# A change to a kernel

A Trainium2 kernel in raw Bass. Each change is traced through the code before it is run; then its result is given, and at the end why.

## The inputs

From the reference program:

~~~python
kernel_name = 'mk_xattn_seq_d4_seqx_r8_687a22'
~~~

The reference program's inputs, by name, type and shape:

~~~text
x: float32 [4, 256, 256]
ctx_2048: float32 [4, 64, 256]
mask_BxS2_ik0: int32 [4, 64]
mask_BxS2_bf1: bool [4, 64]
L0_xattn_q_w: float32 [256, 256]
L0_xattn_q_b: float32 [256]
L0_xattn_kv_w: float32 [256, 512]
L0_xattn_kv_b: float32 [512]
L0_xattn_out_w: float32 [256, 256]
L0_xattn_out_b: float32 [256]
L0_xattn_postnorm_w: float32 [256]
L0_xattn_mlp_w1: float32 [256, 1024]
L0_xattn_mlp_b1: float32 [1024]
L0_xattn_mlp_w2: float32 [1024, 256]
L0_xattn_mlp_b2: float32 [256]
L1_xattn_ln1_scale: float32 [256]
L1_xattn_ln1_offset: float32 [256]
L1_xattn_wq1: float32 [256, 2048]
L1_xattn_bq1: float32 [2048]
L1_xattn_wk1: float32 [256, 2048]
L1_xattn_bk1: float32 [2048]
L1_xattn_wv1: float32 [256, 2048]
L1_xattn_bv1: float32 [2048]
L1_xattn_wo1: float32 [2048, 256]
L1_xattn_bo1: float32 [256]
L1_xattn_bias_k1: float32 [1, 1, 16, 128]
L1_xattn_bias_v1: float32 [1, 1, 16, 128]
L1_xattn_ln2_scale: float32 [256]
L1_xattn_ln2_offset: float32 [256]
L1_xattn_wq2: float32 [256, 2048]
L1_xattn_bq2: float32 [2048]
L1_xattn_wk2: float32 [256, 2048]
L1_xattn_bk2: float32 [2048]
L1_xattn_wv2: float32 [256, 2048]
L1_xattn_bv2: float32 [2048]
L1_xattn_wo2: float32 [2048, 256]
L1_xattn_bo2: float32 [256]
L1_xattn_bias_k2: float32 [1, 1, 16, 128]
L1_xattn_bias_v2: float32 [1, 1, 16, 128]
L1_xattn_ln_mlp_scale: float32 [256]
L1_xattn_ln_mlp_offset: float32 [256]
L1_xattn_w_fc1: float32 [256, 1024]
L1_xattn_b_fc1: float32 [1024]
L1_xattn_w_fc2: float32 [1024, 256]
L1_xattn_b_fc2: float32 [256]
L2_xattn_ln1_w: float32 [256]
L2_xattn_ln1_b: float32 [256]
L2_xattn_q_w: float32 [256, 256]
L2_xattn_q_b: float32 [256]
L2_xattn_k_w: float32 [256, 256]
L2_xattn_k_b: float32 [256]
L2_xattn_v_w: float32 [256, 256]
L2_xattn_v_b: float32 [256]
L2_xattn_cproj_w: float32 [256, 256]
L2_xattn_cproj_b: float32 [256]
L2_xattn_ln2_w: float32 [256]
L2_xattn_ln2_b: float32 [256]
L2_xattn_fc_w: float32 [256, 1024]
L2_xattn_fc_b: float32 [1024]
L2_xattn_proj_w: float32 [1024, 256]
L2_xattn_proj_b: float32 [256]
L3_xattn_ln1_scale: float32 [256]
L3_xattn_ln1_offset: float32 [256]
L3_xattn_wq1: float32 [256, 2048]
L3_xattn_bq1: float32 [2048]
L3_xattn_wk1: float32 [256, 2048]
L3_xattn_bk1: float32 [2048]
L3_xattn_wv1: float32 [256, 2048]
L3_xattn_bv1: float32 [2048]
L3_xattn_wo1: float32 [2048, 256]
L3_xattn_bo1: float32 [256]
L3_xattn_bias_k1: float32 [1, 1, 16, 128]
L3_xattn_bias_v1: float32 [1, 1, 16, 128]
L3_xattn_ln2_scale: float32 [256]
L3_xattn_ln2_offset: float32 [256]
L3_xattn_wq2: float32 [256, 2048]
L3_xattn_bq2: float32 [2048]
L3_xattn_wk2: float32 [256, 2048]
L3_xattn_bk2: float32 [2048]
L3_xattn_wv2: float32 [256, 2048]
L3_xattn_bv2: float32 [2048]
L3_xattn_wo2: float32 [2048, 256]
L3_xattn_bo2: float32 [256]
L3_xattn_bias_k2: float32 [1, 1, 16, 128]
L3_xattn_bias_v2: float32 [1, 1, 16, 128]
L3_xattn_ln_mlp_scale: float32 [256]
L3_xattn_ln_mlp_offset: float32 [256]
L3_xattn_w_fc1: float32 [256, 1024]
L3_xattn_b_fc1: float32 [1024]
L3_xattn_w_fc2: float32 [1024, 256]
L3_xattn_b_fc2: float32 [256]
~~~

## The kernel

This version passes the check below. Parts that the changes do not touch are left out, as marked.

~~~python
import numpy as np
from contextlib import ExitStack
import concourse.bass as bass
from concourse import mybir
F32 = mybir.dt.float32
F32R = mybir.dt.float32r
I32 = mybir.dt.int32
U8 = mybir.dt.uint8
ACT = mybir.ActivationFunctionType
ALU = mybir.AluOpType
AX = mybir.AxisListType
P = 128
D = 256
DH = D // P
B = 4
S = 256
C = 64
TOK = B * S
TILES = TOK // P
H = 16
PAIRS = H // 2
HD = 16
HK = 128
F = 1024
FT = F // P
KEYS0 = S + C
MASKED = -1.0e30
WIDTH = 4 * D + 1
RING = 4
WO = 3 * D + 1
VT0 = 5
ATTN = [("L1", 1), ("L1", 2), ("L3", 1), ("L3", 2)]
COLS = {}
def _col(name, n):
    COLS[name] = (sum(w for _, w in COLS.values()), n)
# ... lines 36 to 55 left out
NCOLS = sum(w for _, w in COLS.values())
ROWS = ["L0_out_b", "L0_mlp_b2", "L1_b_fc2", "L2_cproj_b", "L2_proj_b", "L3_b_fc2"]
UPDATES = [("L0", TILES), ("M0", B), ("T0", TILES), ("T1", TILES), ("M1", B),
           ("L2", TILES), ("M2", B), ("T2", TILES), ("T3", TILES), ("M3", B)]
def rows_before(phase):
    n = 0
    for name, k in UPDATES:
        if name == phase:
            return n
        n += k
    return n
def norms_before(phase):
    n = 0
    for name, k in UPDATES[1:]:
        if name == phase:
            return n
        n += k
    return n
def build(nc, t):
    ctx = ExitStack()
    with ctx:
        def sb(name, shape, dt=F32):
            return ctx.enter_context(nc.sbuf_tensor(name, shape, dt))
        def sem(name):
            return ctx.enter_context(nc.semaphore(name))
# ... lines 81 to 97 left out
        def overlay(name, shape, dt):
            with nc.sbuf_tensor(name, shape, dt) as tile:
                return tile
        arena_r = overlay("arena_r", [P, 16384], F32R)
        arena = sb("arena", [P, 16384])
        A = arena[:, 0:8192].rearrange("p (d g r s k) -> p d g r s k", d=DH, g=2, r=PAIRS, s=4)
        VW = arena[:, 8192:16384].rearrange("p (b r n) -> p b r n", b=B, r=PAIRS)
        oT0 = arena[:, 0:2 * 2 * DH * P].rearrange("p (k u d n) -> p k u d n", k=2, u=2, d=DH)
        kinT = arena[:, 2048:4608].rearrange("p (d b n) -> p d b n", d=DH, b=B)
        w0 = arena[:, 4608:5632].rearrange("p (w d n) -> p w d n", w=2, d=DH)
        V0 = arena[:, 5632:10752].rearrange("p (b t r c) -> p b t r c", b=B, t=VT0, r=PAIRS)
        vw0 = arena[:, 10752:11264].rearrange("p (d r e c) -> p d r e c", d=DH, r=PAIRS, e=2)
        ow0 = arena[:, 11264:11776].rearrange("p (d n) -> p d n", d=DH)
        prob0 = arena[:, 11776:11776 + 4 * 2 * KEYS0].rearrange("p (k n) -> p k n", k=4)
        x0 = arena[:, 14336:16384].rearrange("p (t n) -> p t n", t=TILES)
        HL = sb("HL", [P, DH, 2, KEYS0 + S], F32R)
        first_r = overlay("first_r", [P, 2 * 4 * KEYS0], F32R)
        late_slots = overlay("late_slots", [P, 2 * 4 * KEYS0 + 3 * VT0 * P], F32)
        K0 = first_r[:, :].rearrange("p (m j n) -> p m j n", m=2, j=4)
        PN = H * C + H
        prob = sb("prob", [P, 2, PN])
        wq = sb("wq", [P, 2, 2, D], F32R)
        VT = sb("VT", [P, 2, B * C])
        u = sb("u", [P, 2, D])
        vpart = sb("vpart", [P, 2, D])
        KC = arena[:, 9728:11776].rearrange("p (m b n) -> p m b n", m=4, b=B)
        VC = arena[:, 11776:12800].rearrange("p (b r e c) -> p b r e c", b=B, r=PAIRS, e=2)
# ... lines 125 to 144 left out
        KT = split_a[:, 0:4 * B * C].rearrange("p (k c n) -> p k c n", k=2, c=2)
# ... lines 146 to 154 left out
        sq = sb("sq", [P, D + 1])
        pT_all = sb("pT_all", [P, 4 * VT0 * P])
        pT = pT_all[:, 0:2 * 8 * P].rearrange("p (k c n) -> p k c n", k=2, c=8)
        early_slots = pT_all[:, :].rearrange("p (k n) -> p k n", k=4)
        def pT0(n):
            k = n % 8
            if k < 4:
                return early_slots[:, k, :]
            if k == 4:
                return arena[:, 1024:1024 + VT0 * P]
            at = 2 * 4 * KEYS0 + (k - 5) * VT0 * P
            return late_slots[:, at:at + VT0 * P]
        mx = sb("mx", [P, 2, H])
        mx2 = sb("mx2", [P, 2, H])
# ... lines 169 to 177 left out
        ps = ctx.enter_context(nc.psum_tensor("ps", [P, 8, 512], F32))
        spare_k = nc.dram_tensor("spare_k", (B, 2, 2, P, KEYS0), F32).ap()
        spare_q = nc.dram_tensor("spare_q", (B, 2, 2, P, S), F32).ap()
# ... lines 181 to 198 left out
        proj_dve = sem("proj_dve")
        s0_ps = sem("s0_ps")
        nb_ready = sem("nb_ready")
        p0_ready = sem("p0_ready")
        hl_out = [sem(f"hl_out{i}") for i in range(2)]
        in_k0 = [sem(f"in_k0_{i}") for i in range(2)]
        in_q0 = [sem(f"in_q0_{i}") for i in range(2)]
        q0_set = sem("q0_set")
        row_set = sem("row_set")
        w0_scaled = sem("w0_scaled")
        base_ps = sem("base_ps")
        base_copied = sem("base_copied")
        hl_ready = sem("hl_ready")
        v0_ps = sem("v0_ps")
        v0_ready = sem("v0_ready")
        pv0_ps = sem("pv0_ps")
        o0_ready = sem("o0_ready")
        rinv0_ready = sem("rinv0_ready")
        w0_pool = sem("w0_pool")
        t0_ps = sem("t0_ps")
        pt0_ready = sem("pt0_ready")
        ctx_step = sem("ctx_step")
        wk_step = sem("wk_step")
        wk_split = sem("wk_split")
        kv_ps = sem("kv_ps")
        k_ready = sem("k_ready")
        k_rest = sem("k_rest")
        v_ready = sem("v_ready")
        g_ready = sem("g_ready")
        u_ready = sem("u_ready")
        wq_ready = sem("wq_ready")
        vpart_ready = sem("vpart_ready")
        vacc_ready = sem("vacc_ready")
        crow_ps = sem("crow_ps")
        crow_ready = sem("crow_ready")
        a_ps = sem("a_ps")
        a_act = sem("a_act")
        vw_ps = sem("vw_ps")
        vw_act = sem("vw_act")
        vw_dve = sem("vw_dve")
        z_ready = sem("z_ready")
        zT_ps = sem("zT_ps")
        h_ready = sem("h_ready")
        s_ps = sem("s_ps")
        s_used = sem("s_used")
        s_half = sem("s_half")
        mx2_ready = sem("mx2_ready")
        sub_half = sem("sub_half")
        e_half = sem("e_half")
        p_half = sem("p_half")
        e_ready = sem("e_ready")
        rinv_ready = sem("rinv_ready")
        p_ready = sem("p_ready")
        pT_ps = sem("pT_ps")
        pT_act = sem("pT_act")
        o_ps = sem("o_ps")
        rows_done = sem("rows_done")
        kc_clear = sem("kc_clear")
        q_ps = sem("q_ps")
        q_ready = sem("q_ready")
        pv_ps = sem("pv_ps")
        oT_ready = sem("oT_ready")
        var_ready = sem("var_ready")
        rstd_ready = sem("rstd_ready")
        zm_ready = sem("zm_ready")
        zmT_ps = sem("zmT_ps")
        hm_ready = sem("hm_ready")
        hH_step = sem("hH_step")
        hs_ready = sem("hs_ready")
        w_step = sem("w_step")
        w_split = sem("w_split")
        hidL_ready = sem("hidL_ready")
        f1_ps = sem("f1_ps")
        hid_ready = sem("hid_ready")
        f2_ps = sem("f2_ps")
        dve_step = sem("dve_step")
        def col(name, i=0, n=1):
            at = COLS[name][0] + i
            return cols[:, at:at + n]
        PASSES = ((0, 0), (0, 1), (1, 0))
        HALF = H // 2 * C
        def up_slot(l, b, f):
            if b == 0 and l > 0:
                bank, half = (((0, 4, 5, 6) if l == 2 else (0, 1, 2, 5))[f // 2], f % 2)
            else:
                bank, half = f // 2, f % 2
            return ps[:, bank, half * 256:(half + 1) * 256]
        TURN_M = ((7, 7), (7, 7), (4, 7), (7, 7))
        SCORES = ((0, 1), (2, 5))
        def turn_bank(l, b):
            return TURN_M[l][b] if b < 2 else 4
        JOBS = [("kc", m) for m in range(4)] + [("vc", b) for b in range(B)]
        NJ = len(JOBS)
        def step0(n):
            return n // 16, 4 * (n // 8 % 2) + n % 4, n // 4 % 2
        def base0_out(t):
            bank = 7 - t if t < 4 else 7
            return ps[:, bank, 0:S] if t % 2 else ps[:, bank, 0:KEYS0]
        def v0_out(b, j):
            if j < 2:
                return ps[:, 7 if b else 3, 256 * j:256 * j + 256]
            return ps[:, 7 if b else 2, 0:P]
        block = ctx.enter_context(nc.Block())
        SEQ = (0, 1, 3, 4)
        @block.sync
        def _(sp):
            sp.dma_start(w0, t["w0"]).then_inc(in_base, 16)
            sp.dma_start(kinT[:, :, 0, :], t["kinT"][:, :, 0, :]).then_inc(in_base, 16)
            sp.dma_start(cols[:, :], t["cols"]).then_inc(in_vec, 16)
            sp.dma_start(mask_i[:, :], t["mask_i"]).then_inc(in_vec, 16)
            sp.dma_start(mask_u[:, :], t["mask_u"]).then_inc(in_vec, 16)
            sp.dma_start(bo[:, :, :], t["bo"]).then_inc(in_vec, 16)
            sp.dma_start(arena[:, 10752:11264].rearrange("p (d n) -> p d n", d=DH), t["vw0"]).then_inc(in_vw0, 16)
            def load_mlp(l):
                if l > 0:
                    sp.wait_ge(rows_done, rows_before(f"M{l - 1}") + B)
                sp.dma_start(w1[:, :, :], t["w1"][l]).then_inc(in_w1, 16)
                sp.dma_start(w2[:, :, :], t["w2"][l]).then_inc(in_w2, 16)
            def load_keys(a):
                if a >= 2:
                    sp.wait_ge(wq_ready, (a - 1) * H)
                sp.dma_start(lnb[:, a % 2, :, 0:D], t["lnb"][a]).then_inc(in_ln, 16)
                for h in range(H):
                    n = a * H + h
                    if n >= RING:
                        sp.wait_ge(vw_ps, n - RING + 1)
                        sp.wait_ge(vpart_ready, n - RING + 1)
                    sp.dma_start(ring[:, n % RING, :], t["heads"][a, h]).then_inc(in_ring[n % RING], 16)
            def spread0(b, m):
                q = 2 * b + m
                for w, (spare, at) in enumerate(((spare_k, slice(0, KEYS0)), (spare_q, slice(KEYS0, KEYS0 + S)))):
                    sp.wait_ge(hl_ready, 2 * q + w + 1)
                    sp.dma_start(spare[b, m].rearrange("c p n -> p c n"), HL[:, m, :, at].bitcast(F32))\
                        .then_inc(hl_out[w], 16)
                if b >= 1:
                    sp.wait_ge(s0_ps, 16 * (b - 1) + 8 * m + 8)
                if q == 0:
                    sp.wait_ge(mask_ready, 1)
                    sp.wait_ge(row_set, 32)
                sp.dma_start(K0[96:97, m, :, 0:C].bitcast(F32),
                             mask0[96:97, b * C:(b + 1) * C].bitcast(F32).unsqueeze(1).broadcast_to([1, 4, C]))\
                    .then_inc(in_k0[m], 16)
                sp.wait_ge(hl_out[0], 16 * (q + 1))
                for block, part in enumerate((0, 1, 0)):
                    sp.dma_start(K0[32 * block:32 * block + 32, m, :, :].bitcast(F32),
                                 spare_k[b, m, part].rearrange("(j q) n -> q j n", j=4)).then_inc(in_k0[m], 16)
                sp.wait_ge(hl_out[1], 16 * (q + 1))
                for block, part in enumerate((0, 0, 1)):
                    for e in range(2):
                        at = 32 * block + 16 * e
                        sp.dma_start(Q0[at:at + 16, m, :, e, :].bitcast(F32),
                                     spare_q[b, m, part].rearrange("(j e q) n -> e q j n", j=4, e=2)[e])\
                            .then_inc(in_q0[m], 16)
            sp.wait_ge(q0_set, 1)
            sp.dma_start(K0[96:97, :, :, :].bitcast(F32).rearrange("p m j n -> p (m j n)"),
                         first_q[0:1, 0:2 * 4 * KEYS0].bitcast(F32)).then_inc(row_set, 16)
            sp.wait_ge(pool_set, 1)
            sp.dma_start(first_q[96:97, :].bitcast(F32).rearrange("p (k n) -> p k n", n=P),
                         ones[96:97, :].unsqueeze(1).broadcast_to([1, 32, P])).then_inc(row_set, 16)
            spread0(0, 0)
            sp.dma_start(kinT[:, :, 1:B, :], t["kinT"][:, :, 1:B, :]).then_inc(in_kin, 16)
            spread0(0, 1)
            sp.dma_start(ctxT[:, :, :, :], t["ctxT"]).then_inc(in_w0, 16)
            sp.dma_start(ow0, t["ow0"]).then_inc(in_w0, 16)
            sp.dma_start(x[:, :, :], t["x"]).then_inc(in_w0, 16)
            sp.dma_start(brow[:, :, :], t["brow"]).then_inc(in_w0, 16)
            load_mlp(0)
            for b in range(1, B):
                spread0(b, 0)
                spread0(b, 1)
            sp.wait_ge(s0_ps, TILES * PAIRS)
            load_keys(0)
            load_mlp(1)
            load_keys(1)
            sp.wait_ge(vw_ps, 2 * H)
            sp.wait_ge(vpart_ready, 2 * H)
            sp.dma_start(wp2, t["wp2"]).then_inc(in_l2, 16)
            sp.dma_start(vw2, t["vw2"]).then_inc(in_l2, 16)
            sp.wait_ge(rows_done, rows_before("M1"))
            sp.dma_start(ctxD, t["ctxD"]).then_inc(in_l2, 16)
            load_mlp(2)
            sp.wait_ge(rows_done, rows_before("M2"))
            load_keys(2)
            load_mlp(3)
            load_keys(3)
            for b in range(B):
                sp.wait_ge(rows_done, rows_before("M3") + b + 1)
                sp.dma_start(t["out"][b], x[:, 2 * b:2 * b + 2, :]).then_inc(stored, 16)
            sp.wait_ge(stored, 16 * B)
        @block.gpsimd
        def _(pool):
# ... lines 390 to 406 left out
            def add_row(dst, n, name):
                g.tensor_tensor(dst[:, n, :], x[:, n, :], brow[:, ROWS.index(name), :], ALU.add).then_inc(xb_ready, 1)
            pool.wait_ge(in_vec, 64)
            def split_key(n):
                k, slot = n % 2, n % RING
                pool.wait_ge(in_ring[slot], 16 * (n // RING + 1))
                if n >= 2:
                    pool.wait_ge(kv_ps, n - 1)
                g.tensor_copy(wkH[:, k, :], ring[:, slot, 0:D]).then_inc(wk_step, 1)
                pool.wait_ge(wk_step, n + 1)
                g.tensor_tensor(ring_r[:, slot, 0:D], ring[:, slot, 0:D], wkH[:, k, :].bitcast(F32), ALU.subtract)\
                    .then_inc(wk_split, 1)
# ... lines 419 to 456 left out
            def power(phase, i, width):
                n, k = norms_before(phase) + i, i % 2
                pool.wait_ge(var_ready, n + 1)
                g.tensor_tensor(rstd[:, k, 0:width], var[:, k, 0:width], neg_half[:, 0:width], ALU.pow)\
                    .then_inc(rstd_ready, 1)
# ... lines 462 to 480 left out
            def first_norms(a):
                power(f"T{a}", 0, 1)
                power(f"T{a}", 1, 1)
# ... lines 484 to 560 left out
        def _(pe):
# ... lines 562 to 576 left out
            def turn_m(l, b):
                n, k = l * B + b, b % 2
                pe.wait_ge(zm_ready, n + 1)
                if b >= 1:
                    pe.wait_ge(hm_ready, n)
                for d in range(DH):
                    for u in range(2):
                        at = d * 256 + u * P
                        last = nc.tensor.transpose(ps[:, turn_bank(l, b), at:at + P],
                                                   z[:, k, u, d * P:(d + 1) * P], ident[:, :])
                last.then_inc(zmT_ps, 1)
# ... lines 588 to 621 left out
            def attend0():
                N = TILES * PAIRS
                def base(t):
                    b, m, w = t // 4, t // 2 % 2, t % 2
                    if t == 1:
                        pe.wait_ge(w0_scaled, 1)
                    for d in range(DH):
                        last = mm(base0_out(t), w0[:, w, d, m * P:(m + 1) * P], kinT[:, d, b, C * w:KEYS0],
                                  start=(d == 0), stop=(d == 1))
                    last.then_inc(base_ps, 1)
# ... lines 632 to 660 left out
                def turn(n):
                    pe.wait_ge(w0_pool, n + 1)
                    if n == 0:
                        pe.wait_ge(hl_ready, 4)
                    else:
                        pe.wait_ge(pt0_ready, n)
                    for c in range(VT0):
                        last = nc.tensor.transpose(ps[:, 4 + c // 4, (c % 4) * P:(c % 4 + 1) * P],
                                                   prob0[:, n % 4, c * P:(c + 1) * P], ident[:, :])
                    last.then_inc(t0_ps, 1)
                def values(n, chunks):
                    if chunks[0] == 0:
                        pe.wait_ge(pt0_ready, n + 4)
                        if n % 16 == 0:
                            pe.wait_ge(v0_ready, 3 * (n // 16) + 3)
                        if n % 8 == 0 and n > 0:
                            pe.wait_ge(o0_ready, n // 8)
                    for c in chunks:
                        for i in range(n, n + 4):
                            b, r, u = step0(i)
                            at = slice(32 * (r % 4), 32 * (r % 4) + 32)
                            last = mm(ps[at, 6, u * P:(u + 1) * P], V0[:, b, c, r, :], pT0(i)[:, c * P:(c + 1) * P],
                                      start=(c == 0), stop=(c == VT0 - 1))
                    if chunks[-1] == VT0 - 1:
                        last.then_inc(pv0_ps, 1)
                def output(g):
                    if g == 0:
                        pe.wait_ge(in_w0, 16 * 4)
                    pe.wait_ge(o0_ready, 2 * (g // 2 + 1))
                    bank = 6 if g == TILES - 2 else 7
                    for d in range(DH):
                        last = mm(ps[:, bank, 256:512], oT0[:, g // 2 % 2, g % 2, d, :], ow0[:, d, :],
                                  start=(d == 0), stop=(d == 1))
                    last.then_inc(o_ps, 1)
                def aside(step, b):
                    more = b + 1 < B
                    t = 4 * (b + 1)
                    if step == 0 and more:
                        pe.wait_ge(in_kin, 16)
                        pe.wait_ge(v0_ready, 3 * b + 3)
                        base(t)
                    elif step == 2 and more:
                        pe.wait_ge(hl_ready, t + 1)
                        base(t + 1)
                    elif step == 5 and b >= 1:
                        if more:
                            pe.wait_ge(hl_ready, t + 2)
                        output(2 * (b - 1))
                    elif step == 6 and b >= 1:
                        pe.wait_ge(rows_done, 2 * (b - 1) + 1)
                        output(2 * (b - 1) + 1)
                    elif step == 8 and more:
                        if b >= 1:
                            pe.wait_ge(rows_done, 2 * b)
                        else:
                            pe.wait_ge(hl_ready, t + 2)
                        base(t + 2)
                    elif step == 10 and more:
                        pe.wait_ge(hl_ready, t + 3)
                        base(t + 3)
                    elif step == 12 and more:
                        pe.wait_ge(hl_ready, t + 4)
                        values_of(b + 1, 0)
                    elif step == 13 and more:
                        values_of(b + 1, 1)
                    elif step == 14 and more:
                        pe.wait_ge(v0_ready, 3 * (b + 1) + 2)
                        values_of(b + 1, 2)
                CHUNKS = {3: (3, 0, 2), 4: (3, 2, 5), 7: (7, 0, 2), 9: (7, 2, 5), 11: (11, 0, 3), 12: (11, 3, 4),
# ... lines 730 to 736 left out
                for i in range(N + 4):
# ... lines 738 to 741 left out
                    if i == N + 3:
                        values(N - 4, range(VT0))
                    elif i >= 7 and i % 16 in CHUNKS:
                        start, first, end = CHUNKS[i % 16]
# ... lines 746 to 779 left out
            def turn_z(tile, n):
                k, at = tile % 2, 256 if tile == 1 else 0
                pe.wait_ge(z_ready, n + 1)
                if n >= 1 and tile != 1:
                    pe.wait_ge(h_ready, n)
                for d in range(DH):
                    last = nc.tensor.transpose(ps[:, 7, at + d * P:at + (d + 1) * P],
                                               z[:, k, 0, d * P:(d + 1) * P], ident[:, :])
                last.then_inc(zT_ps, 1)
# ... lines 789 to 822 left out
                def constant_row():
                    pe.wait_ge(vacc_ready, H * (a + 1))
                    mm(ps[:, 6, 0:D], ones[:, :], vacc[:, :], start=True, stop=False)
                    mm(ps[:, 6, 0:D], ones[0:1, :], bo[:, a, :], start=False, stop=True).then_inc(crow_ps, 1)
# ... lines 827 to 842 left out
                def turn_p(g):
                    n, k = base + g, g % 2
                    pe.wait_ge(p_ready, 8 * a + g + 1)
                    pe.wait_ge(p_half, 8 * a + g + 1)
                    if n >= 1:
                        pe.wait_ge(pT_act, n)
                    for c in range(PAIRS):
                        last = nc.tensor.transpose(ps[:, 3 + c // 4, (c % 4) * P:(c % 4 + 1) * P],
                                                   prob[:, k, c * P:(c + 1) * P], ident[:, :])
                    last.then_inc(pT_ps, 1)
                def output(g):
                    n, k, b = base + g, g % 2, g // 2
                    pe.wait_ge(pT_act, n + 1)
                    if g == 0:
                        pe.wait_ge(crow_ready, a + 1)
                    else:
                        pe.wait_ge(rows_done, rows_before(f"T{a}") + g)
                    for c in range(PAIRS):
                        last = mm(ps[:, 6, 0:D], pT[:, k, c, :], VW[:, b, c, :], start=(c == 0), stop=(c == PAIRS - 1))
                    last.then_inc(o_ps, 1)
# ... lines 863 to 899 left out
                def queries(g):
                    pe.wait_ge(h_ready, base + g + 1)
                    if g >= 1:
                        pe.wait_ge(q_ready, g)
                    for m in range(4):
                        for d in range(DH):
                            last = mm(ps[:, 4, m * P:(m + 1) * P], wp2[:, d, m * P:(m + 1) * P], hT[:, g % 2, d, 0:P],
                                      start=(d == 0), stop=(d == 1))
                    last.then_inc(q_ps, 1)
                def scores(g):
                    k, b = g % 2, g // 2
                    pe.wait_ge(q_ready, g + 1)
                    if g >= 1:
                        pe.wait_ge(s_used, base + g)
                    for m in range(4):
                        for s in range(2):
                            at = slice(C * s, C * s + C)
                            last = mm(ps[:, s, m * P:(m + 1) * P], qT2[at, k, m, :], KC[at, m, b, :], start=True, stop=True)
                    last.then_inc(s_ps, 1)
                def turn_p(g):
                    n, k = base + g, g % 2
                    pe.wait_ge(e_ready, n + 1)
                    pe.wait_ge(pT_act, n)
                    for c in range(PAIRS):
                        last = nc.tensor.transpose(ps[:, 5 + c // 4, (c % 4) * P:(c % 4 + 1) * P],
                                                   prob[:, k, c * P:(c + 1) * P], ident[:, :])
                    last.then_inc(pT_ps, 1)
# ... lines 927 to 940 left out
                def output(g):
                    pe.wait_ge(oT_ready, g + 1)
                    if g >= 1:
                        pe.wait_ge(rows_done, rows_before("L2") + g)
                    for d in range(DH):
                        last = mm(ps[:, 3, 0:D], oT[:, g % 2, d, :], vw2[:, 1, d, :], start=(d == 0), stop=(d == 1))
                    last.then_inc(o_ps, 1)
                def turn_z2(g):
                    if g >= 1:
                        pe.wait_ge(h_ready, base + g)
                    pe.wait_ge(z_ready, base + g + 1)
                    for d in range(DH):
                        last = nc.tensor.transpose(ps[:, 7, d * P:(d + 1) * P],
                                                   z[:, g % 2, 0, d * P:(d + 1) * P], ident[:, :])
                    last.then_inc(zT_ps, 1)
# ... lines 956 to 969 left out
                    if i == TILES - 1:
                        turn_m(2, 0)
                    elif i == TILES:
                        turn_m(2, 1)
                        pe.wait_ge(s_used, base + TILES)
                        up(2, 0, range(0, 4))
                    if 1 <= i <= TILES:
                        values(i - 1)
                    if i == TILES + 1:
                        up(2, 0, range(4, FT))
                        output(TILES - 1)
            def mlp(l):
                base = l * B
                for i in range(1, B + 1):
                    if i == 1 and l == 2:
                        up(l, i, range(0, 6))
                        pe.wait_ge(rows_done, rows_before(f"M{l}"))
                        up(l, i, range(6, FT))
                    elif i < B:
                        up(l, i, range(FT))
                    elif l % 2 == 0:
                        pe.wait_ge(hid_ready, (base + B - 1) * FT + 4)
                        heads_kv(l, 0)
                        heads_kv(l, 1)
                    if i == 1:
                        pe.wait_ge(rows_done, rows_before(f"M{l}"))
                    down(l, i - 1)
            pe.wait_ge(in_base, 32)
            attend0()
            mlp(0)
            keys(0, 0)
            tokens(0, 0)
            keys(1, 1)
            tokens(1, 1)
            mlp(1)
            attend2(2)
            mlp(2)
            keys(2, 3)
            tokens(2, 3)
            keys(3, 4)
            tokens(3, 4)
            mlp(3)
        def job_out(eng, copy, n):
            kind, i = JOBS[n]
            o = ps[:, n % 7, :]
            if kind == "kc":
                c = COLS["L2_k_b"][0] + i
                for j in range(4):
                    at = slice(32 * j, 32 * j + 32)
                    last = copy(KC[at, i, :, j % 2 * C:(j % 2 + 1) * C], o[at, 0:B * C].rearrange("p (b n) -> p b n", b=B),
                                cols[at, c:c + 1])
                return last
            ov = o[:, 0:D].rearrange("p (r e c) -> p r e c", r=PAIRS, e=2)
            copy(VC[0:C, i, :, 0, 0:HD], ov[0:C, :, 0, :], None)
            return copy(VC[C:P, i, :, 1, 0:HD], ov[C:P, :, 1, :], None)
        @block.scalar
        def _(act):
            a_ = nc.scalar.activation
            def copy(out, in_, bias):
                if bias is None:
                    return a_(out, in_, ACT.Copy)
                return a_(out, in_, ACT.Identity, bias=bias)
            act.wait_ge(pool_set, 1)
            a_(mx2[:, 0, 0:1], ones[:, 0:1], ACT.Exp)
            act.wait_ge(in_vec, 64)
            def base0(t):
                m, w = t // 2 % 2, t % 2
                b, at = t // 4, slice(KEYS0, KEYS0 + S) if w else slice(0, KEYS0)
                act.wait_ge(base_ps, t + 1)
                if b >= 1:
                    act.wait_ge(hl_out[w], 16 * (2 * (b - 1) + m + 1))
                if t == 1:
                    act.wait_ge(w0_scaled, 2)
                a_(HL[:, m, 0, at], base0_out(t), ACT.Identity,
                   bias=qb0[:, m:m + 1] if w else col("L0_k_b", m)).then_inc(base_copied, 1)
            def values_of0(b, j):
                act.wait_ge(v0_ps, 3 * b + max(j, 1) + 1)
                o = v0_out(b, j)
                if j < 2:
                    last = a_(V0[:, b, 3 * j:3 * j + 2, :, HD * j:HD * j + HD],
                              o.rearrange("p (t r c) -> p t r c", t=2, r=PAIRS), ACT.Copy)
                else:
                    a_(V0[0:C, b, 2, :, 0:HD], o[0:C, 0:P].rearrange("p (r c) -> p r c", r=PAIRS), ACT.Copy)
                    last = a_(V0[C:P, b, 2, :, HD:2 * HD], o[C:P, 0:P].rearrange("p (r c) -> p r c", r=PAIRS), ACT.Copy)
                last.then_inc(v0_ready, 1)
            def exp0(n):
                act.wait_ge(nb_ready, n + 1)
                if n >= 2:
                    act.wait_ge(rinv0_ready, n - 1)
                if n >= 4:
                    act.wait_ge(t0_ps, n - 3)
                for e in range(2):
                    last = a_(prob0[:, n % 4, e * KEYS0:(e + 1) * KEYS0], ps[:, 2 * (n % 2) + e, 0:KEYS0], ACT.Exp,
                              bias=nb[:, n % 2, e:e + 1], scale=-1.0, accum_out=sm[:, n % 2, e:e + 1])
                last.then_inc(p0_ready, 1)
            def values0(half):
                b, d = half // 2, half % 2
                act.wait_ge(pv0_ps, 2 * (half + 1))
                if b >= 2 and d == 0:
                    act.wait_ge(o_ps, 2 * (b - 1))
                a_(oT0[:, b % 2, :, d, :], ps[:, 6, 0:2 * P].rearrange("p (u n) -> p u n", u=2), ACT.Identity,
                   bias=col("L0_v_b", d)).then_inc(o0_ready, 1)
            MLP = (("L0_postnorm_w", "zero", "L0_mlp_b1", ACT.Gelu_apprx_tanh),
                   ("L1_ln_mlp_scale", "L1_ln_mlp_offset", "L1_b_fc1", ACT.Gelu),
                   ("L2_ln2_w", "L2_ln2_b", "L2_fc_b", ACT.Gelu_apprx_tanh),
                   ("L3_ln_mlp_scale", "L3_ln_mlp_offset", "L3_b_fc1", ACT.Gelu))
            def turned_m(l, b):
                n, k = l * B + b, b % 2
                scale, offset, _, _ = MLP[l]
                act.wait_ge(zmT_ps, n + 1)
                for dst in (hT, hH):
                    for d in range(DH):
                        last = a_(dst[:, k, d, :], ps[:, turn_bank(l, b), d * 256:(d + 1) * 256], ACT.Identity,
                                  scale=col(scale, d), bias=col(offset, d))
                last.then_inc(hm_ready, 1)
            def gelus(l, b, fs):
                n = l * B + b
                _, _, bias, gelu = MLP[l]
                for f in fs:
                    if f % 2 == 0:
                        act.wait_ge(f1_ps, n * FT + f + 2)
                    a_(hidH[:, b % 2, f, :], up_slot(l, b, f), gelu, bias=col(bias, f))
                    a_(hid[:, (b + 1) % 2, f, :], up_slot(l, b, f), gelu, bias=col(bias, f)).then_inc(hid_ready, 1)
                    if f == FT // 2 - 1 and 1 <= b < B - 1:
                        turned_m(l, b + 1)
            N = TILES * PAIRS
            for t in range(4):
                base0(t)
            act.wait_ge(consts_ready, 1)
            for j in range(3):
                values_of0(0, j)
            for i in range(N + 4):
                step, b = i % 16, i // 16
                if i < N:
                    exp0(i)
                if b + 1 < B:
                    if step in (0, 2, 8, 10):
                        base0(4 * (b + 1) + (0, 2, 8, 10).index(step))
                    elif step == 13:
                        values_of0(b + 1, 0)
                        values_of0(b + 1, 1)
                    elif step == 14:
                        values_of0(b + 1, 2)
                if i == N - 1:
                    turned_m(0, 0)
                elif i == N + 1:
                    gelus(0, 0, range(0, 4))
                    turned_m(0, 1)
                elif i == N + 2:
                    gelus(0, 0, range(4, FT))
                if i >= 12 and i % 16 in (13, 4):
                    values0((i - 12) // 8)
                elif i == N + 3:
                    values0(TILES - 1)
            def plus_one(n):
                at = 256 if n % TILES == 1 else 0
                act.wait_ge(zT_ps, n + (2 if n % TILES == 0 else 1))
                a_(hT[:, n % 2, :, 0:P], ps[:, 7, at:at + D].rearrange("p (d n) -> p d n", d=DH), ACT.Identity,
                   bias=ones[:, 0:1]).then_inc(h_ready, 1)
            def scaled(n, scale, offset, bank=7):
                k = n % 2
                act.wait_ge(zT_ps, n + 1)
                for d in range(DH):
                    last = a_(hT[:, k, d, 0:P], ps[:, bank, d * P:(d + 1) * P], ACT.Identity,
                              scale=col(scale, d), bias=col(offset, d))
                last.then_inc(h_ready, 1)
            def mlp(l):
                for b in range(1, B):
                    if b >= 2:
                        act.wait_ge(f2_ps, l * B + b - 1)
                    gelus(l, b, range(FT))
            def keys(a, seq):
                l, i = ATTN[a]
                if a == 0:
                    act.wait_ge(kvd_ready, 1)
                for step in range(H + 1):
                    n = a * H + step
                    k = n % 2
                    if step < H:
                        act.wait_ge(kv_ps, n + 1)
                        if n >= 2:
                            act.wait_ge(a_ps, n - 1)
                        a_(KT[:, k, 0, :], ps[:, k, 0:B * C], ACT.Identity, bias=kvd[:, 0, n:n + 1]).then_inc(k_ready, 1)
                        if n >= 2:
                            act.wait_ge(vw_ps, n - 1)
                        a_(VT[:, k, :], ps[:, k, 256:512], ACT.Identity, bias=kvd[:, 1, n:n + 1]).then_inc(v_ready, 1)
                        if n >= 2:
                            act.wait_ge(vacc_ready, n - 1)
                        a_(vpart[:, k, :], ring[:, n % RING, WO:WO + D], ACT.Copy, scale=col(f"{l}_bias_v{i}", step))\
                            .then_inc(vpart_ready, 1)
                    if step >= 1:
                        n, h = n - 1, step - 1
                        k = n % 2
                        act.wait_ge(a_ps, n + 1)
                        slots = slice(0, 4, 3) if h % 2 == 0 else slice(1, 3)
                        a_(A[:, :, :, h // 2, slots, :].rearrange("p d g s k -> p (d g) s k"),
                           ps[:, 2 + k, :].rearrange("p (dg s k) -> p dg s k", dg=4, s=2), ACT.Copy).then_inc(a_act, 1)
                        act.wait_ge(vw_ps, n + 1)
                        a_(VW[C:P, 1 - h % 2:B:2, h // 2, :], ps[C:P, 4 + k, :].rearrange("p (g n) -> p g n", g=2),
                           ACT.Copy).then_inc(vw_act, 1)
                    if step == 1:
                        plus_one(seq * TILES)
                        plus_one(seq * TILES + 1)
            def tokens(a, seq):
                base = seq * TILES
                scale = float(HK) ** -0.5
                def turned_p(g):
                    n, k = base + g, g % 2
                    act.wait_ge(pT_ps, n + 1)
                    for half in range(2):
                        last = a_(pT[:, k, 4 * half:4 * half + 4, :],
                                  ps[:, 3 + half, :].rearrange("p (c n) -> p c n", c=4), ACT.Copy)
                    last.then_inc(pT_act, 1)
                for g in range(TILES):
                    n, k = base + g, g % 2
                    act.wait_ge(sub_half, 8 * a + g + 1)
                    a_(prob[:, k, 0:HALF], prob[:, k, 0:HALF], ACT.Exp, scale=-scale).then_inc(e_half, 1)
                    act.wait_ge(s_used, n + 1)
                    a_(prob[:, k, HALF:H * C], prob[:, k, HALF:H * C], ACT.Exp, scale=-scale)
                    act.wait_ge(mx2_ready, 8 * a + g + 1)
                    a_(prob[:, k, H * C:PN], mx2[:, k, :], ACT.Exp, scale=-scale).then_inc(e_ready, 1)
                    if g >= 1:
                        turned_p(g - 1)
                    if g + 2 < TILES:
                        plus_one(base + g + 2)
                    if a % 2 == 1 and g == TILES - 2:
                        turned_m(a, 0)
                if a % 2 == 1:
                    turned_m(a, 1)
# ... lines 1199 to 1202 left out
            def attend2(seq):
# ... lines 1204 to 1210 left out
                for i in range(TILES + 1):
                    if i >= 1:
                        n, k = base + i - 1, (i - 1) % 2
                        act.wait_ge(pT_ps, n + 1)
                        for half in range(2):
                            last = a_(pT[:, k, 4 * half:4 * half + 4, :],
                                      ps[:, 5 + half, :].rearrange("p (c n) -> p c n", c=4), ACT.Copy)
                        last.then_inc(pT_act, 1)
                    if i < TILES:
                        n, k = base + i, i % 2
                        act.wait_ge(s_used, n + 1)
                        a_(prob[:, k, 0:H * C], prob[:, k, 0:H * C], ACT.Exp, scale=float(HD) ** -0.5)\
                            .then_inc(e_ready, 1)
                    if i + 2 < TILES:
# ... lines 1225 to 1245 left out
        def _(dve):
            v = nc.vector
            steps = [0]
            def link(ins):
                steps[0] += 1
                ins.then_inc(dve_step, 1)
                dve.wait_ge(dve_step, steps[0])
            def copy(out, in_, bias):
                if bias is None:
                    return v.tensor_copy(out, in_)
                return v.tensor_scalar(out, in_, bias, None, ALU.add)
            v.memset(Q0[0:96, :, :, :, :].bitcast(F32), 0.0).then_inc(q0_set, 1)
            dve.wait_ge(in_base, 32)
            v.tensor_scalar(w0[:, 1, :, :], w0[:, 1, :, :], -1.0 / HD, None, ALU.mult).then_inc(w0_scaled, 1)
            dve.wait_ge(in_vec, 64)
            v.tensor_scalar(qb0[:, :], col("L0_q_b", 0, DH), -1.0 / HD, None, ALU.mult).then_inc(w0_scaled, 1)
            at_k, at_bias = COLS["L1_bk1"][0], COLS["L1_bias_k1"][0]
            v.tensor_tensor(kvd[:, :, :].rearrange("p w n -> p (w n)"), cols[:, at_k:at_k + 8 * H],
                            cols[:, at_bias:at_bias + 8 * H], ALU.subtract).then_inc(kvd_ready, 1)
            link(v.tensor_copy(mask_f[:, :], mask_i[:, :]))
            v.tensor_scalar(mask0[:, :], mask_f[:, :], 0.0, -MASKED, ALU.is_equal, ALU.mult)
            link(v.tensor_copy(mask2[:, :], mask_u[:, :]))
            v.tensor_scalar(mask2[:, :], mask2[:, :], 0.0, MASKED, ALU.is_equal, ALU.mult).then_inc(mask_ready, 1)
            def split0(t):
                m, w = t // 2 % 2, t % 2
                at = slice(KEYS0, KEYS0 + S) if w else slice(0, KEYS0)
                dve.wait_ge(base_copied, t + 1)
                v.scalar_tensor_tensor(HL[:, m, 1, at], base0_out(t),
                                       qb0[:, m:m + 1] if w else col("L0_k_b", m), HL[:, m, 0, at].bitcast(F32),
                                       ALU.add, ALU.subtract).then_inc(hl_ready, 1)
            for t in range(4):
                split0(t)
            def max0(n):
                dve.wait_ge(s0_ps, n + 1)
                if n >= 2:
                    dve.wait_ge(p0_ready, n - 1)
                j = 2 * (n % 2)
                v.tensor_reduce(nb[:, n % 2, :], ps[:, j:j + 2, 0:KEYS0], AX.X, ALU.min).then_inc(nb_ready, 1)
            def copy0(n):
                dve.wait_ge(t0_ps, n + 1)
                if n >= 8:
                    dve.wait_ge(pv0_ps, (n - 8) // 4 + 1)
                v.tensor_copy(pT0(n), ps[:, 4:6, :].rearrange("p q n -> p (q n)")[:, 0:VT0 * P]).then_inc(pt0_ready, 1)
            def invert0(n):
                k = n % 2
                dve.wait_ge(p0_ready, n + 1)
                if n >= 2:
                    dve.wait_ge(w0_pool, n - 1)
                v.reciprocal(rinv[:, k, 0:2], sm[:, k, 0:2]).then_inc(rinv0_ready, 1)
            def rows0(g):
                dve.wait_ge(o_ps, g + 1)
                dve.wait_ge(xb_ready, g + 1)
                bank = 6 if g == TILES - 2 else 7
                v.tensor_tensor(x0[:, g, :], ps[:, bank, 256:512], x0[:, g, :], ALU.add).then_inc(rows_done, 1)
            def spread(src, k, u, rms):
                if rms:
                    link(v.tensor_tensor_reduce(sq[:, 0:D], src, src, 1.0 / D, 0.0, ALU.mult, ALU.add, mv[:, k, u, 1:2]))
                else:
                    link(v.bn_stats(stat[:, k, u, :], src))
                    link(v.bn_aggr(mv[:, k, u, :], stat[:, k, u, :]))
                return v.tensor_scalar(var[:, k, u:u + 1], mv[:, k, u, 1:2], 1e-6 if rms else 1e-5, None, ALU.add)
            def normalise(dst, src, k, u, rms):
                if rms:
                    return v.tensor_scalar(dst, src, rstd[:, k, u:u + 1], None, ALU.mult)
                return v.tensor_scalar(dst, src, mv[:, k, u, 0:1], rstd[:, k, u:u + 1], ALU.subtract, ALU.mult)
            def mlp_spread(l, b):
                src, rms = (x0, True) if l == 0 else (x, False)
                for u in range(2):
                    last = spread(src[:, 2 * b + u, :], b % 2, u, rms)
                last.then_inc(var_ready, 1)
            def mlp_z(l, b):
                src, rms = (x0, True) if l == 0 else (x, False)
                k = b % 2
                if b >= 2:
                    dve.wait_ge(zmT_ps, l * B + b - 1)
                elif l >= 1:
                    dve.wait_ge(zT_ps, (1, 2, 4)[l - 1] * TILES + TILES - 1 + b)
                dve.wait_ge(rstd_ready, norms_before(f"M{l}") + b + 1)
                for u in range(2):
                    last = normalise(z[:, k, u, :], src[:, 2 * b + u, :], k, u, rms)
                last.then_inc(zm_ready, 1)
            def mlp_split(l, b):
                dve.wait_ge(hm_ready, l * B + b + 1)
                v.tensor_tensor(hL[:, b % 2, :, :], hT[:, b % 2, :, :], hH[:, b % 2, :, :].bitcast(F32), ALU.subtract)\
                    .then_inc(hs_ready, 1)
            N = TILES * PAIRS
            for i in range(N + 3):
                step, b = i % 16, i // 16
                if step in (6, 7) and 1 <= b < B:
                    rows0(2 * (b - 1) + (0 if step == 6 else 1))
                if i < N:
                    max0(i)
                if 1 <= i <= N:
                    invert0(i - 1)
                if step in (1, 3, 9, 11) and b + 1 < B:
                    split0(4 * (b + 1) + (1, 3, 9, 11).index(step))
                if i >= 3:
                    copy0(i - 3)
                if i == 50:
                    dve.wait_ge(rows_done, 2)
                    mlp_spread(0, 0)
                elif i == 52:
                    dve.wait_ge(rows_done, 4)
                    mlp_spread(0, 1)
                elif i in (56, 58):
                    mlp_z(0, (i - 56) // 2)
                elif i == N:
                    mlp_split(0, 0)
            def weights(a, h):
                l, i = ATTN[a]
                n = a * H + h
                k = n % 2
                dve.wait_ge(in_ring[n % RING], 16 * (n // RING + 1))
                if h == 0:
                    dve.wait_ge(g_ready, a + 1)
                link(v.tensor_tensor_reduce(sq[:, :], ring[:, n % RING, 2 * D:WO], lnb[:, a % 2, 1, :], 1.0 / D, 0.0,
                                            ALU.mult, ALU.add, rho[:, k:k + 1]))
                dve.wait_ge(u_ready, n + 1)
                if n >= 2:
                    dve.wait_ge(a_ps, n - 1)
                link(v.tensor_scalar(wq[:, k, 0, :], u[:, k, :], rho[:, k:k + 1], None, ALU.add))
                v.scalar_tensor_tensor(wq[:, k, 1, :], u[:, k, :], rho[:, k:k + 1], wq[:, k, 0, :].bitcast(F32),
                                       ALU.add, ALU.subtract).then_inc(wq_ready, 1)
            def keys_rest(a, h):
                n = a * H + h
                dve.wait_ge(v_ready, n + 1)
                v.scalar_tensor_tensor(KT[:, n % 2, 1, :], ps[:, n % 2, 0:B * C], kvd[:, 0, n:n + 1],
                                       KT[:, n % 2, 0, :].bitcast(F32), ALU.add, ALU.subtract).then_inc(k_rest, 1)
            def mlp(l):
                base = l * B
                def add(b):
                    dve.wait_ge(f2_ps, base + b + 1)
                    dve.wait_ge(xb_ready, TILES * XB_AT[f"M{l}"] + 2 * b + 2)
                    v.tensor_tensor(x[:, 2 * b:2 * b + 2, :], ps[:, 5:7, 0:D], x[:, 2 * b:2 * b + 2, :], ALU.add)\
                        .then_inc(rows_done, 1)
                mlp_split(l, 1)
                for b in range(B):
                    if b == 0:
                        dve.wait_ge(rows_done, rows_before(f"M{l}"))
                    if b + 2 < B:
                        mlp_spread(l, b + 2)
                        mlp_z(l, b + 2)
                    if b >= 1:
                        if b + 1 < B:
                            mlp_split(l, b + 1)
                        add(b - 1)
                if l == 1:
                    dve.wait_ge(zmT_ps, base + B)
                    dve.wait_ge(rows_done, rows_before("M1") + B // 2 + 1)
                    first_z2()
                if l % 2 == 0:
                    dve.wait_ge(zmT_ps, base + B)
                    first_tiles(l, 3 * l // 2, lambda: None)
                add(B - 1)
            def first_z2():
                tile_spread(0)
                tile_spread(1)
                for g in range(2):
                    tile_z("L2", 2 * TILES + g, g)
                    tile_spread(g + 2)
            def first_tiles(a, seq, between):
                tile_spread(0)
                tile_spread(1)
                between()
                weights(a, 0)
                tile_z(f"T{a}", seq * TILES, 0)
                tile_z(f"T{a}", seq * TILES + 1, 1)
                tile_spread(2)
                keys_rest(a, 0)
            def keys(a, seq):
                for h in range(H):
                    n = a * H + h
                    k, par = n % 2, h % 2
                    if h + 1 < H:
                        weights(a, h + 1)
                        keys_rest(a, h + 1)
                    dve.wait_ge(vw_ps, n + 1)
                    v.tensor_copy(VW[0:C, par:B:2, h // 2, :], ps[0:C, 4 + k, :].rearrange("p (g n) -> p g n", g=2))\
                        .then_inc(vw_dve, 1)
            def tile_spread(g):
                spread(x[:, g, :], g % 2, 0, False).then_inc(var_ready, 1)
            def tile_z(phase, n, g):
                k = g % 2
                if n >= 2:
                    dve.wait_ge(zT_ps, n - 1)
                dve.wait_ge(rstd_ready, norms_before(phase) + g + 1)
                normalise(z[:, k, 0, :], x[:, g, :], k, 0, False).then_inc(z_ready, 1)
            def tokens(a, seq):
                base = seq * TILES
                def softmax(g):
                    n, k = base + g, g % 2
                    main = [ps[:, SCORES[k][half], :].rearrange("p (h c) -> p h c", c=C) for half in range(2)]
# ... lines 1438 to 1440 left out
                    def of(stats, half):
                        return stats[:, k, part[half]].unsqueeze(2).broadcast_to([P, H // 2, C])
# ... lines 1443 to 1464 left out
                def add(g):
                    dve.wait_ge(o_ps, TILES + base + g + 1)
                    dve.wait_ge(xb_ready, TILES * XB_AT[f"T{a}"] + g + 1)
                    v.tensor_tensor(x[:, g, :], ps[:, 6, 0:D], x[:, g, :], ALU.add).then_inc(rows_done, 1)
# ... lines 1469 to 1498 left out
                def queries(g):
                    dve.wait_ge(q_ps, g + 1)
                    v.tensor_tensor(qT2[:, g % 2, :, :], ps[:, 4, :].rearrange("p (m n) -> p m n", m=4),
                                    col("L2_q_b", 0, 4).unsqueeze(2).broadcast_to([P, 4, P]), ALU.add)\
                        .then_inc(q_ready, 1)
                def values(g):
                    dve.wait_ge(pv_ps, g + 1)
                    link(v.reciprocal(inv2, ps[:, 2, D:2 * D]))
                    v.tensor_tensor(oT[:, g % 2, :, :], ps[:, 2, 0:D].rearrange("p (d n) -> p d n", d=DH),
                                    inv2.rearrange("p (d n) -> p d n", d=DH), ALU.mult).then_inc(oT_ready, 1)
# ... lines 1509 to 1544 left out
            XB_AT = {"M0": 1, "T0": 2, "T1": 3, "M1": 4, "L2": 5, "M2": 6, "T2": 7, "T3": 8, "M3": 9}
# ... lines 1546 to 1560 left out
def _halves(w):
    return np.ascontiguousarray(np.asarray(w).reshape(-1, P, w.shape[-1]).transpose(1, 0, 2))
def _padded(w):
    out = np.zeros((w.shape[0], H, 32), w.dtype)
    out[:, :, :HD] = w.reshape(w.shape[0], H, HD)
    return out.reshape(w.shape[0], H * 32)
def _padded_bias(v, row16):
    out = np.zeros((H, 32), v.dtype)
    out[:, :HD] = v.reshape(H, HD)
    out[:, HD] = row16
    return out.reshape(4, P).T
def _by_strip(v):
    return v.reshape(4, 2, 2, HD, *v.shape[1:]).transpose(1, 0, 2, *range(3, 3 + v.ndim)).reshape(v.shape)
# ... lines 1574 to 1628 left out
def kernel(**inputs):
# ... lines 1630 to 1633 left out
    for name, a in _layout(inputs).items():
        a = np.ascontiguousarray(a)
        arrays[f"in_{name}_dram"] = a
        t[name] = nc.dram_tensor(f"in_{name}_dram", a.shape, mybir.dt.from_np(a.dtype), kind="ExternalInput").ap()
# ... lines 1638 to 1640 left out
    out = nc.dram_tensor("out_0_dram", (B, S, D), F32, kind="ExternalOutput").ap()
# ... lines 1642 to 1646 left out
~~~

## The check

Each version is built for the chip and then run in the instruction-level simulator with its race detector on. The run must end, and the outputs must be finite and agree with the reference within bounds. A version can fail by a data race, a semaphore race, a deadlock, NaN or inf, wrong values, a read of memory that it has not written, or a refusal by the build. The simulator fills memory that was never written with NaN and refuses most reads of bytes that still belong to an earlier tile.

## Change 1, to the kernel above

~~~diff
--- before.py
+++ after.py
@@ -291,6 +291,7 @@
         NJ = len(JOBS)
         def step0(n):
             return n // 16, 4 * (n // 8 % 2) + n % 4, n // 4 % 2
+        BY_ACT = (1, 3, 9, 11)
         def base0_out(t):
             bank = 7 - t if t < 4 else 7
             return ps[:, bank, 0:S] if t % 2 else ps[:, bank, 0:KEYS0]
@@ -1062,6 +1063,11 @@
                     last = a_(prob0[:, n % 4, e * KEYS0:(e + 1) * KEYS0], ps[:, 2 * (n % 2) + e, 0:KEYS0], ACT.Exp,
                               bias=nb[:, n % 2, e:e + 1], scale=-1.0, accum_out=sm[:, n % 2, e:e + 1])
                 last.then_inc(p0_ready, 1)
+            def copy0(n):
+                act.wait_ge(t0_ps, n + 1)
+                if n >= 8:
+                    act.wait_ge(pv0_ps, (n - 8) // 4 + 1)
+                a_(pT0(n), ps[:, 4:6, :].rearrange("p q n -> p (q n)")[:, 0:VT0 * P], ACT.Copy).then_inc(pt0_ready, 1)
             def values0(half):
                 b, d = half // 2, half % 2
                 act.wait_ge(pv0_ps, 2 * (half + 1))
@@ -1100,6 +1106,8 @@
                 values_of0(0, j)
             for i in range(N + 4):
                 step, b = i % 16, i // 16
+                if i >= 3 and step in BY_ACT:
+                    copy0(i - 3)
                 if i < N:
                     exp0(i)
                 if b + 1 < B:
@@ -1339,7 +1347,7 @@
                     invert0(i - 1)
                 if step in (1, 3, 9, 11) and b + 1 < B:
                     split0(4 * (b + 1) + (1, 3, 9, 11).index(step))
-                if i >= 3:
+                if i >= 3 and i % 16 not in BY_ACT:
                     copy0(i - 3)
                 if i == 50:
                     dve.wait_ge(rows_done, 2)
~~~

### Trace

1. The hunks in order.
- Hunk 1 adds `BY_ACT = (1, 3, 9, 11)`.
- Hunk 2 adds a ScalarE `copy0(n)`: waits on `t0_ps` and `pv0_ps`, reads banks 4 and 5, writes `pT0(n)`, increments `pt0_ready`.
- Hunk 3 calls it before `exp0(i)` when `i >= 3` and `i % 16` is in `BY_ACT`, for `i` in `range(68)`.
- Hunk 4 removes those trips from the VectorE loop, `range(67)`.

2. Coverage. `N = 8 * 8 = 64`. VectorE formerly ran `copy0(n)` for n = 0..63 (i = 3..66). ScalarE now takes i = 3, 9, 11, 17, 19, 25, 27, 33, ..., 59, 65 and 67, that is n = 0, 6, 8, 14, 16, ..., 56, 62 and 64. Trip i = 1 is excluded by `i >= 3`. Trip i = 65 has step 1 and gives n = 62, which VectorE skips, so it is copied once. Trip i = 67 has 67 % 16 = 3, which is in `BY_ACT`, and gives n = 64. VectorE's loop ended at i = 66, so `copy0(64)` is a new call.

3. What does `copy0(64)` wait for? `act.wait_ge(t0_ps, 65)` and `act.wait_ge(pv0_ps, (64 - 8) // 4 + 1)`, which is 15. The only printed increment of `t0_ps` is `last.then_inc(t0_ps, 1)` in `turn(n)`, once per call. The calls to `turn` lie in the left-out lines of `attend0`. The printed lines bound their number: `turn(n)` begins with `pe.wait_ge(w0_pool, n + 1)` and transposes `prob0[:, n % 4, ...]`, which `exp0` fills only for `i < N`. For n ≥ 1 it waits for `pt0_ready >= n`. The last consumer is `values(N - 4, ...)`, covering i = 60..63, and `step0(64)` would give b = 4, beyond `B`. There are 64 probability tiles, so `t0_ps` ends at 64. The wait for 65 is never met.

4. Follow the stall. At i = 67 the new call stands first in the trip, ahead of `elif i == N + 3: values0(TILES - 1)`. The Trainium skill, "PSUM — Partial Sum Buffer", states that the ScalarE queue is strict FIFO, so `values0(7)` never issues and `o0_ready` stops at 7. `output(6)` waits for `o0_ready >= 2 * (3 + 1) = 8` and stalls TensorE. `rows_done` never reaches `rows_before("M0") = 8`, so `mlp(0)` on VectorE blocks. The sync queue never reaches `wait_ge(stored, 64)`.

5. Does a semaphore race come earlier, now that two engines increment `pt0_ready`? The chain is: `copy0(n)` waits for `t0_ps >= n + 1`; `turn(n)` waits for `pt0_ready >= n`; that count needs copies 0..n-1 complete, because copy n cannot start before `turn(n)`. For n = 6: VectorE's `copy0(5)` makes 6, `turn(6)` makes `t0_ps` 7, ScalarE's `copy0(6)` makes 7, `turn(7)` makes 8, VectorE's `copy0(7)` makes 8. Each value has one possible producer, and `values` waiting for `n + 4` is met by the same ordered count.

6. Bank conflicts on 4 and 5. The ScalarE read follows `turn(n)` through `t0_ps` and precedes `turn(n + 1)` through `pt0_ready`. For n = 0, `turn(0)` waits for `hl_ready >= 4`, which covers `split0` reads of banks 7..4, and `base0` precedes `split0` through `base_copied`. At the tail, `gelus(0, 0, range(4, FT))` uses banks 2 and 3, and `turn_m(0, 0)` and `turn_m(0, 1)` use bank 7. No other engine meets the copy there.

7. Overwrite of `pT0(n)`. The `pv0_ps` wait is carried over unchanged: n = 8 needs 1, meaning `values(0, ...)` has finished with slot 0; n = 62 needs 14, covering tiles 52..55 and slot 6. ScalarE's n % 8 is 0 or 6, so it writes `early_slots[:, 0]` or `late_slots` at 2560 + 640. Both are F32 SBUF, written from an F32 PSUM source of 640 columns, which is within the 4K PSUM free size in the Trainium skill, "ScalarE: Activation LUTs".

8. An earlier cycle? ScalarE at i = 3 waits for `turn(0)`, which needs `w0_pool >= 1`, fed by `exp0(0)` and `invert0(0)`, both issued earlier. At i = 11 it needs `pv0_ps >= 1`, the same wait that VectorE made at its own i = 11. TensorE's order of `scores`, `turn` and `values` is partly left out, so an earlier stall is not established; it would be the same kind of failure.

9. Weighing. The riskiest accesses, the shared `pt0_ready` and banks 4 and 5, are ordered by the `turn` and `copy0` chain. The extra `copy0(64)` at i = 67 waits for a 65th increment of `t0_ps` on every schedule. The forecast is a hang at the end of the first attention phase.

Verdict before the run: it deadlocks (chance of passing: 3 in 100).

### Result

The version deadlocked.

~~~text
DeadlockException: Deadlock detected!
simulate(): machine quiescent with 25 timeline(s) still parked — deadlock:
  core 0 I-10501: parked on SemWait { wait: SyncWait { sync_type: semaphore, id: 179, ant_name: Some("o_ps"), wait_mode: sem_ge_imm, wait_value: Some(7), wait_reg: None }, receive_overhead_ns: 11 }
  core 0 I-213: parked on SemWait { wait: SyncWait { sync_type: semaphore, id: 161, ant_name: Some("vw_ps"), wait_mode: sem_ge_imm, wait_value: Some(1), wait_reg: None }, receive_overhead_ns: 0 }
  core 0 I-3038: parked on SemWait { wait: SyncWait { sync_type: semaphore, id: 140, ant_name: Some("o0_ready"), wait_mode: sem_ge_imm, wait_value: Some(8), wait_reg: None }, receive_overhead_ns: 29 }
  core 0 I-614: parked on SemWait { wait: SyncWait { sync_type: semaphore, id: 186, ant_name: Some("var_ready"), wait_mode: sem_ge_imm, wait_value: Some(3), wait_reg: None }, receive_overhead_ns: 35 }
[cut]
~~~

## Trying a fix

Step 3 found it: `copy0(64)` at i = 67 waits for a 65th increment of `t0_ps`. The message, cut before any `t0_ps` line, shows step 4's consequence: `o0_ready` parked at 8 and `o_ps` at 7. ScalarE needs VectorE's old bound, i below `N + 3`.

~~~diff
--- before.py
+++ after.py
@@ -1107,5 +1107,5 @@
             for i in range(N + 4):
                 step, b = i % 16, i // 16
-                if i >= 3 and step in BY_ACT:
+                if 3 <= i < N + 3 and step in BY_ACT:
                     copy0(i - 3)
                 if i < N:
~~~

With the bound, i = 67 makes no copy, i = 65 still gives `copy0(62)`, and the two engines cover n = 0 to 63 once each. `values0(7)` then issues and `output(6)` gets its eighth `o0_ready`. The hidden risk is a race on `pt0_ready`, or on a slot of `pT0` whose earlier reader or writer was ordered only through VectorE, such as `late_slots` or the reuse of `pT_all` after the phase. The chains in steps 5 to 7 make a pass likelier than not. Chance of passing: 77 in 100.

The patched version passed the check.

The run confirms that the bounded call lets the program finish with accepted values and no reported race; the patched version was not run on a chip. The patch cures the fault. It adds no wait and gives up no part of the change: ScalarE keeps 16 copies, n = 62 among them, and VectorE keeps 48. The forecast's doubts about `pt0_ready` and the `pT0` slots did not show. The printed lines show no second place to mend.

## Why change 1 failed

The deciding rule comes from the code: on a semaphore that is only incremented, as `t0_ps` is here, a `wait_ge` above its final count never passes. Before the change, VectorE's `range(N + 3)` limited `copy0` to n = 0..63, while ScalarE's extra trip served only `values0(TILES - 1)`. A chip would hang as well (not run), since the count is unreachable there too.

The trace in hindsight. The forecast was right, and steps 2 and 3 decided it. Step 3 inferred the count of 64 `turn` calls, whose call sites are left out; both runs agree with it.

Step 4 is false in "so `mlp(0)` on VectorE blocks": the message shows a wait parked on `o_ps >= 7`, likely that of VectorE's `rows0(6)`. Its call is in left-out lines, and it must come before `mlp(0)`, whose wait for `rows_done` at 8 needs its increment.

Step 8's doubt is settled: no earlier stall occurred, and the patched version ran to the end. It keeps the shared `pt0_ready` of step 5, with ScalarE's last increment at n = 62, and the check reported no race on it.

To carry over. When some trips of a step move to another engine by a test on `i % 16`, compare the ranges of the two loops and run the last trips by hand. Check each resulting wait value against the producer's final count.
